# A change to a kernel

A Trainium2 kernel in Tile. Each change is traced through the code before it is run; then its result is given, and at the end why.

## The inputs

The reference program's inputs, by name, type and shape:

~~~text
x: float32 [4, 256, 256]
ctx_512: float32 [4, 64, 64]
g_xattn: float32 [4]
g_ffn: float32 [4]
L0_xattn_Wq: float32 [2048, 256]
L0_xattn_w_kc_q: float32 [16, 128, 192]
L0_xattn_w_kc_kv: float32 [16, 128, 64]
L0_xattn_W_qr: float32 [16, 192, 64]
L0_xattn_W_kr: float32 [16, 64, 64]
L0_xattn_Wo: float32 [256, 2048]
L0_ffn_gate_w: float32 [16, 256]
L0_ffn_gate_b: float32 [16]
L0_ffn_w1: float32 [16, 176, 256]
L0_ffn_b1: float32 [16, 176]
L0_ffn_w2: float32 [16, 256, 176]
L0_ffn_b2: float32 [16, 256]
L0_ffn_w3: float32 [16, 176, 256]
L0_ffn_b3: float32 [16, 176]
L0_ffn_ws1: float32 [352, 256]
L0_ffn_bs1: float32 [352]
L0_ffn_ws2: float32 [256, 352]
L0_ffn_bs2: float32 [256]
L0_ffn_ws3: float32 [352, 256]
L0_ffn_bs3: float32 [352]
L1_xattn_Wq: float32 [2048, 256]
L1_xattn_w_kc_q: float32 [16, 128, 192]
L1_xattn_w_kc_kv: float32 [16, 128, 64]
L1_xattn_W_qr: float32 [16, 192, 64]
L1_xattn_W_kr: float32 [16, 64, 64]
L1_xattn_Wo: float32 [256, 2048]
L1_ffn_w1: float32 [1024, 256]
L1_ffn_b1: float32 [1024]
L1_ffn_w2: float32 [256, 1024]
L1_ffn_b2: float32 [256]
L2_xattn_Wq: float32 [256, 256]
L2_xattn_Wkv_expand: float32 [512, 64]
L2_xattn_Wout: float32 [256, 256]
L2_ffn_weight: float32 [256, 256]
L2_ffn_bias: float32 [256]
L3_xattn_Wq: float32 [256, 256]
L3_xattn_Wkv_expand: float32 [512, 64]
L3_xattn_Wout: float32 [256, 256]
L3_ffn_gate_w: float32 [256, 8]
L3_ffn_w_gate_up: float32 [8, 256, 1024]
L3_ffn_w_down: float32 [8, 512, 256]
L3_ffn_shared_gate_up: float32 [256, 1024]
L3_ffn_shared_down: float32 [512, 256]
~~~

## The kernel

This version passes the check below. Parts that the changes do not touch are left out, as marked.

~~~python
from contextlib import ExitStack
import numpy as np
import concourse.bass as bass
import concourse.tile as tile
from concourse import mybir
from concourse.masks import make_identity
from concourse._compat import with_exitstack
F32 = mybir.dt.float32
BF16 = mybir.dt.bfloat16
F16 = mybir.dt.float16
I32 = mybir.dt.int32
U32 = mybir.dt.uint32
AF = mybir.ActivationFunctionType
ALU = mybir.AluOpType
AX = mybir.AxisListType
P = 128
B, S, D = 4, 256, 256
T = B * S
NT = T // P
TH = 512
NG = T // TH
TPG = TH // P
L, DC = 64, 64
NH, DK, CQ, CQH, R = 16, 128, 192, 96, 64
NP = NH // 2
NQ = NH // 4
EPS = 1e-5
NEG = -1e30
LOWEST = -3e38
TAKEN = 3e38
ROUND = 12582912.0
E0, F0, FC0 = 16, 176, 88
X0 = E0 + 2
K0 = 6
E3, F3 = 8, 512
K3 = 2
def _blocks(experts, keep):
    return (T * keep + experts * (P - 1)) // P
NB0, NB3 = _blocks(E0, K0), _blocks(E3, K3)
SURE0, SURE3 = 55, 20
W0U = 4 * F0
W0, W3 = W0U + 2 * D, 4 * F3 + 4 * D
BIG = E3 * W3
X0W = E0 * W0
HALF = 16384
EARLY3 = 4
HIDDEN = EARLY3 * W3
C_SLOTS = 3
FIXED = 2 * DC + 8 + 2 * E0 + E0 + 8 + 2 * E3 + 4 + NB0 + 8 + 2 * NT + 1 + L + 2 + 1
FIXED16 = P + NB0 + P + E0 * E0
@with_exitstack
def tile_flamingo(ctx: ExitStack, tc: tile.TileContext, a: dict, out: bass.AP):
    nc = tc.nc
    const = ctx.enter_context(tc.tile_pool(name="const", bufs=1))
    sb = ctx.enter_context(tc.tile_pool(name="sb", bufs=2))
    dram = ctx.enter_context(tc.tile_pool(name="dram", bufs=1, space=bass.MemoryType.DRAM))
    psum = ctx.enter_context(tc.tile_pool(name="psum", bufs=2, space=bass.MemoryType.PSUM))
    def ps_mm():
        return psum.tile([P, 512], F32, tag="mm", name="mm", bufs=4)
    def ps_wide():
        return psum.tile([P, 2, 512], F32, tag="wide", name="wide", bufs=2)
    def t4(shape, name, dtype=F32):
        return sb.tile(shape, dtype, tag="t4", name=name, bufs=6)
    def region(tag, cols, name):
        return sb.tile([P, cols], F32, tag=tag, name=name, bufs=1)
    class Carver:
        def __init__(self, *regions):
            self.left = list(regions)
        def __call__(self, shape, dtype=F32):
            n = int(np.prod(shape[1:]))
            words = n if dtype in (F32, I32) else (n + 1) // 2
            i = next(i for i, r in enumerate(self.left) if r.shape[1] >= words)
            cut = self.left[i][: shape[0], :words]
            self.left[i] = self.left[i][:, words:]
# ... lines 75 to 81 left out
    def small(shape, name, bufs=3):
        return sb.tile(shape, F32, tag=name, name=name, bufs=bufs)
    kept: dict = {}
    copies = [0]
    def evacuate(dst, src):
        copies[0] += 1
        if copies[0] % 2:
            nc.scalar.copy(dst, src)
        else:
            nc.vector.tensor_copy(dst, src)
    stream = const.tile([P, NT, D], F32, tag="x", name="x")
    x = [stream[:, t, :] for t in range(NT)]
    big = const.tile([P, BIG], F32, tag="big", name="big")
    def load_x(t, engine):
        engine.dma_start(out=x[t], in_=a["x"][t * P : (t + 1) * P, :])
    for t in range(TPG):
        load_x(t, nc.scalar if t % 2 else nc.sync)
    ident = const.tile([P, P], F32, tag="ident", name="ident")
    make_identity(nc, ident)
    ones = const.tile([P, P], F32, tag="ones", name="ones")
    nc.gpsimd.memset(ones, 1.0)
    eps = const.tile([P, 1], F32, tag="eps", name="eps")
    nc.gpsimd.memset(eps, EPS)
    def output_bias(name, src):
        c = const.tile([P, D], F32, tag="b2", name=name)
        nc.gpsimd.dma_start(out=c[: src.shape[0]], in_=src)
        return c
    fixed = const.tile([P, FIXED], F32, tag="fixed", name="fixed")
    fixed16 = const.tile([P, FIXED16], F16, tag="fixed16", name="fixed16")
    left, left16 = [fixed], [fixed16]
    def take(n, pieces=left):
        cut, pieces[0] = pieces[0][:, :n], pieces[0][:, n:]
        return cut
# ... lines 115 to 121 left out
    block = take(NB0)
    full = take(8)
# ... lines 124 to 128 left out
    place = take(P, left16)
    block16 = take(NB0, left16)
    before = take(P, left16)
    upto = take(E0 * E0, left16).rearrange("p (e f) -> p e f", e=E0)
    ones16 = const.tile([P, P], F16, tag="ones16", name="ones16")
    causal16 = const.tile([P, L], BF16, tag="causal16", name="causal16")
    ident16 = const.tile([P, P], BF16, tag="ident16", name="ident16")
    bias_0 = const.tile([96, 2 * F0], BF16, tag="bias_0", name="bias_0")
    shared_is = const.tile([96, 2], BF16, tag="shared_is", name="shared_is")
    bd_k = const.tile([P, B, P], F32, tag="bd_k", name="bd_k")
    ctxT = const.tile([DC, B, 2, L], F32, tag="ctxT", name="ctxT")
    tg = const.tile([P, 8], F32, tag="tg", name="tg")
    def whole(src, parts=P):
        def load(w):
            nc.sync.dma_start(out=w[:parts, : src.shape[1]], in_=src)
        return load
    def halves(src, n):
        def load(w):
            nc.sync.dma_start(
                out=w[:, : n * src.shape[1]].rearrange("p (c f) -> p c f", c=n),
                in_=src.rearrange("(c p) f -> p c f", p=P),
            )
        return load
    def head_attention(layer, quant):
        def load(w):
            nc.sync.dma_start(out=w[:, :1024], in_=a[f"L{layer}_q_out"])
            nc.sync.dma_start(out=w[:DC, 1024:1536], in_=a[f"L{layer}_kv"])
            if quant:
                nc.sync.dma_start(
                    out=w[:, 1536:2048].rearrange("p (c d) -> p c d", c=2),
                    in_=a["L2_weight"].rearrange("(c p) d -> p c d", p=P),
                )
        return load
# ... lines 162 to 171 left out
    at = [0, 0]
    def issue(upto=C_SLOTS):
        while at[0] < len(loads) and at[0] - at[1] < upto:
            name, load = loads[at[0]]
            w = sb.tile([P, 2048], F32, tag="C", name=f"w_{name}", bufs=C_SLOTS)
            load(w)
            loaded[name] = w
            at[0] += 1
    def used(name):
        del loaded[name]
        at[1] += 1
        issue()
    def load_experts0(lo, hi):
        w = big[:, lo * W0 : hi * W0].rearrange("p (e n) -> p e n", n=W0)
        for name, parts, at, n in (("w13", P, 0, W0U), ("w2", FC0, W0U, 2 * D)):
            nc.sync.dma_start(
                out=w[:parts, :, at : at + n],
                in_=a[f"L0_{name}"][:, lo * n : hi * n].rearrange("p (e n) -> p e n", n=n),
            )
    def load_experts3(lo, hi, after=None):
        for e in range(lo, hi):
            w = big[:, e * W3 : (e + 1) * W3]
            for name, at, n in (("w_gate_up", 0, 2), ("w_down", 4 * F3, 4)):
                src = a[f"L3_{name}"][e]
                ld = nc.sync.dma_start(
                    out=w[:, at : at + n * src.shape[1]].rearrange("p (c f) -> p c f", c=n),
                    in_=src.rearrange("(c p) f -> p c f", p=P),
                )
                if after is not None:
                    tc.add_manual_dep(
                        ld.ins,
                        after.ins.name,
                        mybir.DependencyInfo(mybir.DependencyClass.Sync, mybir.DependencyReason.DATA),
                        reason="not beside the sums' loads",
                    )
# ... lines 207 to 222 left out
    context = sb.tile([P, 512], F32, tag="low", name="context", bufs=1)
    ctx2, kvr = (context[:, i * B * DC : (i + 1) * B * DC].rearrange("p (b d) -> p b d", b=B) for i in range(2))
    nc.sync.dma_start(out=ctx2.rearrange("p b d -> p (b d)"), in_=a["ctx"])
    b2_0 = const.tile([P, D], F32, tag="b2", name="b2_0")[:X0]
    nc.sync.dma_start(out=b2_0, in_=a["L0_b2"])
    def prepare():
        work = t4([P, 1024], "work")
# ... lines 230 to 244 left out
        ps = ps_mm()
# ... lines 246 to 249 left out
        ps = ps_mm()
# ... lines 251 to 254 left out
        bias_t = sb.tile([P, 512], F32, tag="low", name="bias_t", bufs=1)[:96, : 2 * F0]
# ... lines 256 to 264 left out
        for rows in (slice(32, 64), slice(64, 96), slice(64, 96)):
# ... lines 266 to 272 left out
        for sums in (*sums0, *sums3):
            zeroed(sums[T:], zeros)
        yield
    sums0 = [dram.tile([T + P, D], F32, tag=f"sums0{i}", name=f"sums0{i}") for i in range(2)]
    sums3 = [dram.tile([T + P, D], F32, tag="sums3", name="sums3")]
    def zeroed(rows, zeros):
        nc.sync.dma_start(out=rows.rearrange("(p r) d -> p (r d)", p=P), in_=zeros[:, : rows.shape[0] * D // P])
    def tiled(rows, layer):
        order = "(p t) d -> p t d" if layer == 0 else "(t p) d -> p t d"
        return rows[:T].rearrange(order, t=NT)
    def keep_rows(sums, layer):
        for t in range(NT):
            nc.sync.dma_start(out=tiled(sums, layer)[:, t, :], in_=x[t])
    def layernorm(g):
        mv = small([P, TPG, 2], "mv")
        for i in range(TPG):
            st = small([P, 6], "st")
            nc.vector.bn_stats(st, x[g * TPG + i])
            nc.vector.bn_aggr(mv[:, i, :], st)
        rstd = small([P, TPG], "rstd")
        nc.scalar.activation(rstd, mv[:, :, 1], AF.Sqrt, bias=eps)
        nc.vector.reciprocal(rstd, rstd)
        xn = []
        for i in range(TPG):
            n = sb.tile([P, D], F32, tag="xn", name="xn", bufs=6)
            nc.vector.tensor_scalar(
                n, x[g * TPG + i], mv[:, i, 0:1], rstd[:, i : i + 1], ALU.subtract, ALU.mult
            )
            xn.append(n)
        return xn
    def transposed(tiles, dtype=F32):
        xT = sb.tile([P, 2, TH], dtype, tag="xT", name="xT", bufs=2)
        for c in range(2):
            ps = ps_mm()
            for i, n in enumerate(tiles):
                nc.tensor.transpose(ps[:, i * P : (i + 1) * P], n[:, c * P : (c + 1) * P], ident)
            evacuate(xT[:, c, :], ps)
        return xT
    def normalised():
        out = []
        for g in range(NG):
            xn = layernorm(g)
            out.append((transposed(xn), xn))
        return out
    def mm2(ps, w, xT):
        for c in range(2):
            nc.tensor.matmul(ps, w(c), xT[:, c, :], start=(c == 0), stop=(c == 1))
    def exponentials(e, src):
        groups, n = e.shape[1], e.shape[2]
        mx = sb.tile([P, 16], F32, tag="mx", name="mx", bufs=3)[:, :groups]
        nc.vector.tensor_reduce(mx, src, AX.X, ALU.max)
        nc.vector.tensor_tensor(e, src, mx.unsqueeze(2).to_broadcast([P, groups, n]), ALU.subtract)
        nc.scalar.activation(e, e, AF.Exp)
    def weights(e):
        groups, n = e.shape[1], e.shape[2]
        sm = sb.tile([P, 16], F32, tag="sm", name="sm", bufs=3)[:, :groups]
        nc.vector.tensor_reduce(sm, e, AX.X, ALU.add)
        nc.vector.reciprocal(sm, sm)
        nc.gpsimd.tensor_tensor(e, e, sm.unsqueeze(2).to_broadcast([P, groups, n]), ALU.mult)
    def softmax_inplace(e, src):
        exponentials(e, src)
        weights(e)
    def transposed_pairs(e):
        aT = t4([P, NP, P], "attnT")
        ev = e.rearrange("p h l -> p (h l)")
        for half in range(2):
            ps = ps_mm()
            for i in range(4):
                pr = half * 4 + i
                nc.tensor.transpose(ps[:, i * P : (i + 1) * P], ev[:, pr * P : (pr + 1) * P], ident)
            nc.scalar.copy(aT[:, half * 4 : half * 4 + 4, :].rearrange("p i t -> p (i t)"), ps)
        return aT
    def gated_add(t, ps, gate):
        nc.vector.scalar_tensor_tensor(x[t], ps, gate, x[t], ALU.mult, ALU.add)
    def in_flight(scores, attend, gate):
        made, outs = {}, {}
        for i in range(NT + 3):
            if i < NT:
                made[i] = scores(i)
            if i >= 3:
                gated_add(i - 3, outs.pop(i - 3)[:, :D], gate)
            if 1 <= i <= NT:
                weights(made[i - 1])
            if 2 <= i < NT + 2:
                outs[i - 2] = attend(i - 2, made.pop(i - 2))
    def in_turn(n, first, second):
        pending = None
        for i in range(n):
            made = first(i)
            if pending is not None:
                second(i - 1, pending)
            pending = made
        second(n - 1, pending)
# ... lines 366 to 440 left out
    def fold_output(w_kv, parts):
        wvo = sb.tile([P, NP, D], F32, tag="wvo", name="wvo", bufs=1)
# ... lines 443 to 464 left out
    def at_once(steps):
        while True:
            try:
                next(steps)
            except StopIteration as end:
                return end.value
    def streamed(name, cols, n):
        return [
            lambda i=i: (loaded[f"{name}{i}"][:, :cols], n, lambda: used(f"{name}{i}")) for i in range(2)
        ]
    def latents():
        t = big[:, HALF:].rearrange("p (g r t) -> p g r t", g=NG, r=NP)
        return [t[:, g] for g in range(NG)]
    def latent_attend(qcT, wvo, gate, swapped=False):
        vos: dict = {}
        def values(b):
            v = region(("wqk", "weff")[b % 2], 2048, "vo").rearrange("p (q j o) -> p q j o", q=4, j=2)
            for r in range(2):
                pss = [ps_mm() for _ in range(2)]
                for a_ in range(2):
                    for j, ps in enumerate(pss):
                        rows = slice(j * DC, (j + 1) * DC)
                        nc.tensor.matmul(
                            ps[a_ * L : (a_ + 1) * L, :],
                            bd_k[rows, b, j * L : (j + 1) * L],
                            wvo[rows, 4 * r + a_ : 4 * r + a_ + 3 : 2, :],
                            start=True,
                            stop=True,
                        )
                for j, ps in enumerate(pss):
                    evacuate(v[:, 2 * r : 2 * r + 2, (1 - j) if swapped and b >= B // 2 else j, :], ps.rearrange("p (q o) -> p q o", q=2))
            vos[b] = v.rearrange("p q j o -> p (q j) o")
        def scores(t):
            g, i = divmod(t, TPG)
            if t % 2 == 0:
                values(t // 2)
            ps = ps_wide()
            for pr in range(NP):
                q, a_ = divmod(pr, 2)
                nc.tensor.matmul(
                    ps[:, q // 2, q % 2 * 256 : (q % 2 + 1) * 256].rearrange("p (j a l) -> p j a l", j=2, a=2)[:, :, a_, :],
                    qcT[g][:, pr, i * P : (i + 1) * P],
                    bd_k[:, t // 2, :],
                    start=True,
                    stop=True,
                )
            e = t4([P, NH, L], "attn")
            exponentials(e, ps.rearrange("p a (h l) -> p (a h) l", l=L))
            return e
        def attend(t, e):
            aT, vo = transposed_pairs(e), vos[t // 2]
            ps = ps_mm()
            for s in range(NP):
                nc.tensor.matmul(ps[:, :D], aT[:, s, :], vo[:, s, :], start=(s == 0), stop=(s == NP - 1))
            return ps
        in_flight(scores, attend, gate)
    def attention0(gate):
# ... lines 522 to 524 left out
        ring = region("weff", 2048, "rotated").rearrange("p (i s t) -> p i s t", i=2, s=2)
# ... lines 526 to 586 left out
        def finished(f, g):
            for up, ps in enumerate(sums.pop((f, g))):
                last.append(nc.scalar.copy(qcT[g][:, 2 * f + up, :], ps))
# ... lines 590 to 614 left out
        tc.add_manual_dep(
# ... lines 616 to 625 left out
    def fold1():
        w_qr = loaded["L1_qr"][:CQH].rearrange("q (s h r) -> q s h r", s=2, h=NH)
        inner = t4([P, NP, DK], "inner")
        for h8 in range(2):
            w_kcT = loaded[f"L1_qk{h8}"][:CQH].rearrange("q (h s k) -> q h s k", h=NP, s=2)
            ps = ps_mm()
            for i in range(4):
                for s in range(2):
                    for j in range(2):
                        nc.tensor.matmul(
                            ps[j * R : (j + 1) * R, i * DK : (i + 1) * DK],
                            w_qr[:, s, h8 * NP + 2 * i + j, :],
                            w_kcT[:, 2 * i + j, s, :],
                            start=(s == 0),
                            stop=(s == 1),
                        )
            evacuate(inner[:, h8 * 4 : h8 * 4 + 4, :].rearrange("r i k -> r (i k)"), ps)
            used(f"L1_qk{h8}")
            yield
        used("L1_qr")
        w_kr = loaded["L1_kv"][:, NH * DC : NH * DC + NP * DC].rearrange("r (i d) -> r i d", i=NP)
        folded = t4([DK, NP, 2, DC], "folded")
        pss = [ps_mm() for _ in range(2)]
        for i in range(NP):
            for j, ps in enumerate(pss):
                rows = slice(j * R, (j + 1) * R)
                nc.tensor.matmul(
                    ps[:, i * DC : (i + 1) * DC], inner[rows, i, :], w_kr[rows, i, :], start=True, stop=True
                )
        for j, ps in enumerate(pss):
            evacuate(folded[:, :, j, :], ps.rearrange("k (i d) -> k i d", i=NP))
        folded = folded.rearrange("k i j d -> k (i j) d")
        yield
        weff = region("weff", 2048, "weff").rearrange("p (c n) -> p c n", c=2)
        for h8 in range(2):
            w_q = loaded[f"L1_wq{h8}"].rearrange("k (h d) -> k h d", h=NP)
            for c in range(2):
                ps = ps_mm()
                for i in range(NP):
                    nc.tensor.matmul(
                        ps[:, i * DC : (i + 1) * DC],
                        w_q[:, i, c * P : (c + 1) * P],
                        folded[:, h8 * NP + i, :],
                        start=True,
                        stop=True,
                    )
                evacuate(weff[:, c, h8 * 512 : (h8 + 1) * 512], ps)
                if c:
                    used(f"L1_wq{h8}")
                yield
        wvo = yield from fold_output(loaded["L1_kv"][:, : NH * DC], streamed("L1_wo", 2048, NP))
        used("L1_kv")
        return weff, wvo
    def attention1(gate):
        weff, wvo = kept.pop("fold1")
        qcT = latents()
        xT = [transposed(layernorm(0))]
        for g in range(NG):
            for pr in range(NP):
                if g == 0 and pr == NP // 2:
                    xT.append(transposed(layernorm(1)))
                ps = ps_mm()
                mm2(ps, lambda c: weff[:, c, pr * P : (pr + 1) * P], xT[g])
                evacuate(qcT[g][:, pr, :], ps)
        latent_attend(qcT, wvo, gate)
    def keys_values(layer, kbd, vbd):
        w_kv = loaded[f"L{layer}"][:DC, 1024:1536]
        nc.gpsimd.memset(vbd, 0.0)
        kbd = kbd.rearrange("p (h b i l) -> p h b i l", h=2, b=B, i=4)
        vbd = vbd.rearrange("p (b r j d) -> p b r j d", b=B, r=NP, j=2)
        for half in range(2):
            ps = ps_mm()
            kT = ps[:, : B * L].rearrange("p (b l) -> p b l", b=B)
            nc.tensor.matmul(kT, w_kv[:, half * P : (half + 1) * P], ctxT[:, :, 0, :], start=True, stop=True)
            for b in range(B):
                nc.vector.tensor_tensor(
                    kbd[:, half, b],
                    kT[:, b : b + 1, :].to_broadcast([P, 4, L]),
                    which.unsqueeze(2).to_broadcast([P, 4, L]),
                    ALU.mult,
                )
        for b in range(B):
            ps = ps_mm()
            nc.tensor.matmul(
                ps[:, :D], ctxT[:, b].rearrange("d j l -> d (j l)"), w_kv[:, D : 2 * D], start=True, stop=True
            )
            psv = ps[:, :D].rearrange("p (r j d) -> p r j d", r=NP, j=2)
            for j in range(2):
                rows = slice(j * L, (j + 1) * L)
                evacuate(vbd[rows, b, :, j, :], psv[rows, :, j, :])
        return kbd, vbd
    def attention23(layer, gate, kbd, vbd):
# ... lines 718 to 720 left out
        products, qT = [], []
        for g in range(NG):
            xT = transposed(layernorm(g))
            pss = [ps_mm() for _ in range(2)]
# ... lines 725 to 727 left out
        for pss in products:
            q = sb.tile([P, 2, TH], F32, tag="xT", name="qT", bufs=2)
# ... lines 730 to 771 left out
        def attend(t, e):
# ... lines 773 to 784 left out
            cT = sb.tile([P, 2 * P], F32, tag="xn", name="ctxTok", bufs=6)
# ... lines 786 to 795 left out
    def keyed(layer, gate):
        if layer == 2:
            values = region("wqk", 2048, "values")
            kept[2] = keys_values(2, region("weff", 2048, "kbd2"), values[:, :1024])
            kept["values"] = values[:, 1024:]
        attention23(layer, gate, *kept.pop(layer))
        if layer == 2:
            kept[3] = keys_values(3, region("wvo", 2048, "kbd3"), kept.pop("values"))
    def chosen(xT, w, n, keep, bias, gate, extra, cut):
# ... lines 805 to 835 left out
        cw = sb.tile([P, NT, X0], F32, tag="cw", name="cw", bufs=1)[:, :, : n + extra]
# ... lines 837 to 849 left out
        return cw, gated, mask
    def placed(mask, n, keep, nb, stride, number, cut, keeping):
        order = [cut([P, NT, 8 + n]) for _ in range(2)]
        for o in order:
# ... lines 854 to 858 left out
        ps = ps_mm()
        pos_ps = ps[:, : (NT + 1) * n].rearrange("p (t e) -> p t e", e=n)
        nc.tensor.matmul(pos_ps, before, m16, start=True, stop=False)
        for j in range(1, NT + 1):
            nc.tensor.matmul(pos_ps[:, j:, :], ones16, m16[:, : NT + 1 - j, :], start=False, stop=(j == NT))
        step, at = 1, 0
# ... lines 865 to 907 left out
        hit = [cut([P, NT, P], F16) for _ in range(2)]
        val = [cut([P, NT, nb], F16) for _ in range(2)]
        ps = ps_mm()
        src = ps[:, :nb]
        for k in range(keep):
# ... lines 913 to 927 left out
            yield
        none = cut([P, nb])
        scatter = keeping([P, nb], I32)
        gather = keeping([P, nb], I32)
        nc.vector.tensor_scalar(none, src, 0.0, spare, ALU.is_equal, ALU.mult)
        nc.vector.scalar_tensor_tensor(scatter, src, -1.0, none, ALU.add, ALU.add)
        nc.vector.tensor_scalar(gather, scatter, T - 1, None, ALU.bitwise_and)
        passed = own.rearrange("p k m -> p (k m)").bitcast(F16)[:, : nb * n].rearrange("p (b e) -> p b e", e=n)
        expert = keeping([P, nb])
        offset = keeping([1, nb], I32)
        used_blocks = keeping([1, 1], I32)
        nc.vector.tensor_copy(used_blocks, ends[0:1, n - 1 : n])
        nc.vector.tensor_tensor(
            passed,
            block[:, :nb].unsqueeze(2).to_broadcast([P, nb, n]),
            ends.unsqueeze(1).to_broadcast([P, nb, n]),
            ALU.is_ge,
        )
        nc.vector.tensor_reduce(expert, passed, AX.X, ALU.add)
        nc.vector.tensor_scalar(expert, expert, n - 1.0, None, ALU.min)
        nc.vector.tensor_scalar(offset, expert[0:1], float(stride), None, ALU.mult)
        return gather, scatter, expert, offset, used_blocks
    def stored(normal, layer, n):
        xd = dram.tile([T, D + n], F32, tag=f"xd{layer}", name=f"xd{layer}")
        for g, xn in enumerate(normal):
            for i, n in enumerate(xn):
                t = g * TPG + i
                nc.sync.dma_start(out=tiled(xd, layer)[:, t, :D], in_=n)
        return xd
    def with_weights(xd, layer, gated):
        nc.sync.dma_start(out=tiled(xd, layer)[:, :, D:], in_=gated)
    class Experts:
        def __init__(self, route, xd, n, nb, stride, width, chunk, sums, w, bias, hTs, between):
            self.gather, self.scatter, self.expert, self.offset, self.used = route
            self.xd, self.experts, self.nb, self.stride = xd, n, nb, stride
            self.width, self.chunk, self.n = width, chunk, width // chunk
            self.sums, self.w, self.bias, self.hTs = sums, w, bias, hTs
            self.between = between
            self.ring = [sb.tile([P, 4, D], F32, tag="xT", name="ring", bufs=2) for _ in range(2)]
            self.weight: dict = {}
            self.xs: dict = {}
            self.at: dict = {}
            self.st: dict = {}
        def fetch(self, b):
            xs = sb.tile([P, D + self.experts], F32, tag="xn", name="xs", bufs=6)
            nc.gpsimd.indirect_dma_start(
                out=xs,
                out_offset=None,
                in_=self.xd,
                in_offset=bass.IndirectOffsetOnAxis(ap=self.gather[:, b : b + 1].bitcast(U32), axis=0),
            )
            self.xs[b] = xs
        def turn(self, b):
            st = t4([P, 1024], "blk")
            ps = ps_mm()
            for c in range(2):
                nc.tensor.transpose(ps[:, c * P : (c + 1) * P], self.xs[b][:, c * P : (c + 1) * P], ident)
            nc.vector.tensor_copy(st[:, :D], ps[:, :D])
            n = self.experts
            own = small([P, E0], "own")
            w = self.weight[b] = small([P, 1], "weight", 4)
            nc.vector.scalar_tensor_tensor(
                own[:, :n],
                block[:, :n],
                self.expert[:, b : b + 1],
                self.xs.pop(b)[:, D:],
                ALU.is_equal,
                ALU.mult,
                accum_out=w,
            )
            self.st[b] = st
            self.at[b] = nc.tensor.value_load(
                self.offset[0:1, b : b + 1], min_val=0, max_val=self.stride * (self.w.shape[1] // self.stride - 1)
            )
        def up(self, b):
# ... lines 1003 to 1005 left out
            if self.bias is not None:
# ... lines 1007 to 1017 left out
                gate, lin = ps[:, 0, :n], ps[:, 0, n : 2 * n]
            else:
                for c in range(2):
                    for k in range(2):
# ... lines 1022 to 1029 left out
            nc.scalar.activation(s, gate, AF.Silu)
            nc.vector.scalar_tensor_tensor(s, lin, self.weight.pop(b), s, ALU.mult, ALU.mult)
        def turn_hidden(self, b):
            st, f = self.st[b], self.chunk
            ps = ps_mm()
            for j in range(self.n):
                nc.tensor.transpose(ps[:f, j * P : (j + 1) * P], st[:, D + j * f : D + (j + 1) * f], ident)
            hT = self.hTs(st, b)
            nc.scalar.copy(hT, ps[:f, : self.n * P])
            self.st[b] = st, hT
        def down(self, b):
            (st, hT), r = self.st.pop(b), self.at.pop(b) + 4 * self.width
            ps = ps_mm()
            for j in range(self.n):
                nc.tensor.matmul(
                    ps[:, :D],
                    hT[:, j * P : (j + 1) * P],
                    self.w[: self.chunk, bass.ds(r + j * D, D)],
                    start=(j == 0),
                    stop=(j == self.n - 1),
                )
            y = self.ring[b // 4 % 2][:, b % 4, :]
            if b % 2:
                nc.vector.tensor_copy(y, ps[:, :D])
            else:
                nc.scalar.copy(y, ps[:, :D])
            nc.gpsimd.indirect_dma_start(
                out=self.sums[b % len(self.sums)],
                out_offset=bass.IndirectOffsetOnAxis(ap=self.scatter[:, b : b + 1].bitcast(U32), axis=0),
                in_=y,
                in_offset=None,
                compute_op=ALU.add,
            )
        def run(self, sure):
            self.blocks(0, sure, self.between)
            used = nc.values_load(self.used, min_val=0, max_val=self.nb)
            with tc.If(used > sure):
                self.blocks(sure, self.nb, lambda i: None)
        def blocks(self, first, last, between):
            for b in range(first, min(first + 4, last)):
                self.fetch(b)
            for i in range(first, last + 2):
                if i + 4 < last:
                    self.fetch(i + 4)
                if i < last:
                    self.turn(i)
                if i >= first + 2:
                    self.turn_hidden(i - 2)
                if first < i <= last:
                    self.up(i - 1)
                if i >= first + 2:
                    self.down(i - 2)
                between(i)
    def in_three(n, first, second, third):
        for i in range(n + 2):
            for k, f in enumerate((first, second, third)):
                if 0 <= i - k < n:
                    f(i - k)
    def ffn0(gate):
        normal = normalised()
        xT = [xt for xt, _ in normal]
        xd = stored([xn for _, xn in normal], 0, E0)
        work, places = big[:, X0W : BIG - 400], Carver(big[:, BIG - 400 :])
        cut = Carver(work)
        route: list = []
        def routing():
            cw, gated, mask = yield from chosen(xT, gate0, E0, K0, gate0_b, gate, 2, cut)
            route.append(cw)
            with_weights(xd, 0, gated)
            route.append((yield from placed(mask, E0, K0, NB0, W0, number0, cut, places)))
        steps = routing()
        next(steps)
# ... lines 1102 to 1104 left out
        def up(t):
# ... lines 1106 to 1111 left out
            for c in range(2):
                for j in range(2):
                    nc.tensor.matmul(
                        ps[:, j, : 2 * F0], xT[g][:, c, i * P : (i + 1) * P], s13[:, j, c, :], start=False, stop=(c == 1)
                    )
            st = t4([P, 1024], "shared")
            s = st[:, : 2 * F0].rearrange("p (j f) -> p j f", j=2)
            nc.scalar.activation(s, ps[:, :, :F0], AF.Silu)
            nc.vector.tensor_tensor(s, ps[:, :, F0 : 2 * F0], s, ALU.mult)
            held[t] = st
            next(steps, None)
        def turn(t):
            ps = ps_mm()
            for j in range(4):
                nc.tensor.transpose(ps[:FC0, j * P : (j + 1) * P], held[t][:, j * FC0 : (j + 1) * FC0], ident)
            nc.scalar.copy(held[t][:FC0, 512:], ps[:FC0])
            next(steps, None)
        def down(t):
            hT = held.pop(t)[:FC0, 512:]
            ps = ps_mm()
            for j in range(4):
# ... lines 1133 to 1135 left out
            pt = ps_mm()
            nc.tensor.transpose(pt[:X0, :P], route[0][:, t, :], ident)
            cwT = sb.tile([P, D], F32, tag="xn", name="cwT", bufs=6)[:X0, :P]
            nc.scalar.copy(cwT, pt[:X0, :P])
            nc.tensor.matmul(ps[:, :D], cwT, b2_0, start=False, stop=True)
            gated_add(t, ps[:, :D], gate)
        in_three(NT, up, turn, down)
        for _ in steps:
            pass
        used("L0_s13")
        used("L0_s2")
        keep_rows(sums0[0], 0)
        placing = route[1]
        expert = placing[2]
        choice = places([96, NB0], BF16)
        nc.vector.tensor_scalar(choice, expert[:96], expert_of, None, ALU.is_equal)
        def hTs(st, b):
            return st[:FC0, 432:688]
        fold = fold1()
        ended = []
        ternary = ternary1()
        def between(i):
            if i % 3 == 2 and not ended:
                try:
                    next(fold)
                except StopIteration as end:
                    ended.append(end.value)
            if i > 32 and ended:
                next(ternary, None)
        moe = Experts(placing, xd, E0, NB0, W0, F0, FC0, sums0, big[:, : E0 * W0], (bias_0, choice), hTs, between)
        moe.run(SURE0)
        kept["fold1"] = ended[0]
        for t in range(NT):
            if t % TPG == 0:
                tiles = slice(t, t + TPG)
                nc.sync.dma_start(out=stream[:, tiles, :], in_=tiled(sums0[0], 0)[:, tiles, :])
                more = t4([P, TPG, D], "more")
                nc.scalar.dma_start(out=more, in_=tiled(sums0[1], 0)[:, tiles, :])
            if t % 2 == 0:
                two, its = slice(t, t + 2), slice(t % TPG, t % TPG + 2)
                done = nc.vector.tensor_tensor(stream[:, two, :], stream[:, two, :], more[:, its, :], ALU.add)
        load_experts3(0, EARLY3, done)
        for _ in ternary:
            pass
    def ffn3(gate):
        normal = normalised()
        xT = [xt for xt, _ in normal]
        xd = stored([xn for _, xn in normal], 3, E3)
        cut = Carver(*(region(tag, 2048, "scratch3") for tag in ("weff", "wqk")))
        route: list = []
        def routing():
            _, gated, mask = yield from chosen(xT, gate3, E3, K3, None, gate, 0, cut)
            with_weights(xd, 3, gated)
            route.append((yield from placed(mask, E3, K3, NB3, W3, number3, cut, cut)))
        steps = routing()
        next(steps)
        gu = loaded["L3_sgu"].rearrange("p (c k n) -> p c k n", c=2, k=2)
        dn = loaded["L3_sd"][:, :1024].rearrange("p (f o) -> p f o", f=4)
        held: dict = {}
        def up(t):
            g, i = divmod(t, TPG)
            ps = ps_wide()
            for c in range(2):
                for k in range(2):
                    nc.tensor.matmul(
                        ps[:, k, :], xT[g][:, c, i * P : (i + 1) * P], gu[:, c, k, :], start=(c == 0), stop=(c == 1)
                    )
            st = t4([P, 1024], "shared")
            s = st[:, :F3]
            nc.scalar.activation(s, ps[:, 0, :], AF.Silu)
            nc.vector.tensor_tensor(s, ps[:, 1, :], s, ALU.mult)
            held[t] = st
            next(steps, None)
        def turn(t):
            ps = ps_mm()
            for j in range(4):
                nc.tensor.transpose(ps[:, j * P : (j + 1) * P], held[t][:, j * P : (j + 1) * P], ident)
            nc.scalar.copy(held[t][:, 512:], ps)
            next(steps, None)
        def down(t):
            hT = held.pop(t)[:, 512:]
            ps = ps_mm()
            for j in range(4):
                nc.tensor.matmul(ps[:, :D], hT[:, j * P : (j + 1) * P], dn[:, j, :], start=(j == 0), stop=(j == 3))
            gated_add(t, ps[:, :D], gate)
        in_three(NT, up, turn, down)
        for _ in steps:
            pass
        used("L3_sgu")
        used("L3_sd")
        keep_rows(sums3[0], 3)
        hidden = region("wvo", 2048, "hidden3")
        def hTs(st, b):
            return hidden[:, (b % 4) * 512 : (b % 4 + 1) * 512]
        moe = Experts(route[0], xd, E3, NB3, W3, F3, P, sums3, big, None, hTs, lambda i: None)
        moe.run(SURE3)
    def ternary(k):
        return loaded[f"L1_w{k}"][:, :1024].bitcast(BF16)
    def three_terms(terms, v, rest):
        nc.scalar.copy(terms[0], v)
        nc.gpsimd.tensor_tensor(rest, v, terms[0], ALU.subtract)
        nc.vector.tensor_copy(terms[1], rest)
        nc.vector.tensor_tensor(terms[2], rest, terms[1], ALU.subtract)
    def ternary1():
        n = D * 1024
        sums = small([P, 2], "sums", 1)
        for k in range(2):
            part = small([P, 16], "part", 2)
            for i in range(4):
                nc.vector.tensor_reduce(
                    part[:, i * 4 : (i + 1) * 4],
                    loaded[f"L1_w{k + 1}"][:, i * 512 : (i + 1) * 512].rearrange("p (a b) -> p a b", a=4),
                    AX.X,
                    ALU.add,
                    apply_absolute_value=True,
                )
                yield
            nc.vector.tensor_reduce(sums[:, k : k + 1], part, AX.X, ALU.add)
        ps = ps_mm()
        nc.tensor.matmul(ps[:, :2], ones, sums, start=True, stop=True)
        thr = small([P, 2], "thr", 1)
        nthr = small([P, 2], "nthr", 1)
        nc.vector.tensor_scalar(thr, ps[:, :2], 1.0 / n, 0.7, ALU.mult, ALU.mult)
        nc.vector.tensor_scalar(nthr, thr, -1.0, None, ALU.mult)
        for k in range(2):
            for i in range(4):
                v = loaded[f"L1_w{k + 1}"][:, i * 512 : (i + 1) * 512]
                low = sb.tile([P, 512], F32, tag="low", name="low", bufs=1)
                nc.vector.tensor_scalar(low, v, nthr[:, k : k + 1], None, ALU.is_le)
                nc.vector.scalar_tensor_tensor(
                    ternary(k + 1)[:, i * 512 : (i + 1) * 512], v, thr[:, k : k + 1], low, ALU.is_ge, ALU.subtract
                )
                yield
    def ffn1(gate):
# ... lines 1270 to 1273 left out
        def inputs(g):
            two = sb.tile([P, 2, 2, TH], BF16, tag="xT", name="xT", bufs=2)
# ... lines 1276 to 1309 left out
        def down(g, terms):
            for i in range(TPG):
# ... lines 1312 to 1321 left out
                y = sb.tile([P, D], F32, tag="xn", name="y", bufs=6)
# ... lines 1323 to 1328 left out
    def quantised(q, v, inv):
        nc.vector.tensor_scalar(q, v, inv, ROUND, ALU.mult, ALU.add)
        nc.vector.tensor_scalar(q, q, ROUND, 127.0, ALU.subtract, ALU.min)
        nc.vector.tensor_scalar(q, q, -128.0, None, ALU.max)
    def ffn2(gate):
# ... lines 1334 to 1347 left out
        ps = ps_mm()
# ... lines 1349 to 1355 left out
        ps = ps_mm()
        nc.tensor.matmul(ps[:, :D], ones, diag.rearrange("p c o -> p (c o)"), start=True, stop=True)
        evacuate(wsb, ps[:, :D])
        for g in range(NG):
            xn = layernorm(g)
            xs = small([P, TPG], "xs")
            xi = small([P, TPG], "xi")
            for i, n in enumerate(xn):
                nc.vector.tensor_reduce(xs[:, i : i + 1], n, AX.X, ALU.max, apply_absolute_value=True)
            nc.vector.tensor_scalar(xs, xs, 1.0 / 127.0, 1e-12, ALU.mult, ALU.max)
            nc.vector.reciprocal(xi, xs)
            for i, n in enumerate(xn):
                quantised(n, n, xi[:, i : i + 1])
            xqT = transposed(xn, BF16)
            for i in range(TPG):
# ... lines 1371 to 1375 left out
                y = sb.tile([P, D], F32, tag="xn", name="y", bufs=6)
                nc.vector.scalar_tensor_tensor(y, ps[:, :D], xs[:, i : i + 1], wsb, ALU.mult, ALU.mult)
                nc.vector.tensor_tensor(y, y, bias_2, ALU.add)
                gated_add(g * TPG + i, y, gate)
    steps = [
        attention0,
        ffn0,
        attention1,
        ffn1,
        lambda gate: keyed(2, gate),
        ffn2,
        lambda gate: keyed(3, gate),
        ffn3,
    ]
    for i, step in enumerate(steps):
        k = 4 * (i % 2) + i // 2
        step(tg[:, k : k + 1])
    for i in range(4):
        rows = slice(i * T // 4, (i + 1) * T // 4)
        to, of = (v[rows].rearrange("(p r) d -> p (r d)", r=4) for v in (out, sums3[0]))
        engine = nc.scalar if i % 2 else nc.sync
        engine.dma_start(out=to, in_=of)
def _rope(length, dim):
    f32 = np.float32
    inv = f32(1.0) / np.power(f32(10000.0), np.arange(0, dim, 2, dtype=f32) / f32(dim))
    f = np.arange(length, dtype=f32)[:, None] * inv[None, :].astype(f32)
    return np.repeat(np.sin(f), 2, axis=-1), np.repeat(np.cos(f), 2, axis=-1)
def _halves(w):
    return w.reshape(2, P, -1).transpose(1, 0, 2).reshape(P, -1)
def _layout(i):
    a = {
        "x": i["x"].reshape(T, D),
        "ctx": np.tile(i["ctx_512"].transpose(1, 0, 2).reshape(L, -1), (2, 1)),
# ... lines 1409 to 1412 left out
    a["ropeq"] = np.stack([np.tile(ropeq[:64], (2, 1, 1, 1)), np.tile(ropeq[64:], (4, 1, 1, 1))], axis=1)
# ... lines 1414 to 1416 left out
    ropek = np.tile(np.stack([cos, sin], axis=1), (2, 1, 1))
# ... lines 1418 to 1453 left out
    a["L0_b13"] = np.tile(np.pad(np.concatenate([b1, b3], axis=1), ((0, 32 - X0), (0, 0))), (3, 1))
# ... lines 1455 to 1469 left out
def _fixed(i, ropek):
    row = np.arange(P)[:, None]
# ... lines 1472 to 1494 left out
    def beside(parts, dtype):
        parts = [p.reshape(P, -1) if p.ndim > 1 else np.tile(p, (P, 1)) for p in parts]
        return np.concatenate(parts, axis=1).astype(dtype)
    return beside(wide, np.float32), beside(narrow, np.float16)
def kernel(**inputs):
# ... lines 1500 to 1504 left out
    aps = {
        k[3:]: nc.dram_tensor(k, v.shape, mybir.dt.from_np(v.dtype), kind="ExternalInput").ap()
        for k, v in arrays.items()
    }
    out = nc.dram_tensor("out_dram", (T, D), F32, kind="ExternalOutput").ap()
# ... lines 1510 to 1514 left out
~~~

## The check

Each version is built for the chip and then run in the instruction-level simulator with its race detector on. The run must end, and the outputs must be finite and agree with the reference within bounds. A version can fail by a data race, a semaphore race, a deadlock, NaN or inf, wrong values, a read of memory that it has not written, or a refusal by the build. The simulator fills memory that was never written with NaN and refuses most reads of bytes that still belong to an earlier tile. Tile gives a tile its slot at its first write; tiles of one tag take their slots in the order in which the code first writes them, while other ready work may be reordered; a deadlock over slots is found when the kernel is built. The race detector takes semaphore waits and drains, with what follows from them, as order. Queue order serves between TensorE's matmuls and transposes, except in the row-tile case below; on another engine it does not order a compute instruction's write after an earlier compute instruction's read, whatever the distance. It also counts as data races, when nothing orders them, two engines on one PSUM bank and 32-partition quadrant, reads included; two matmuls from different row tiles of one tiling mode into one bank and quadrant; and two Pool instructions in which different Q7 cores both read or both write the same 16 partitions, the cores being counted from each operand's start partition. A wait on an engine's compute instruction covers its earlier compute instructions. Most reads of SBUF or PSUM bytes last written under another tensor's name are refused, padding included.

## Change 1, to the kernel above

~~~diff
--- before.py
+++ after.py
@@ -38,6 +38,7 @@
     return (T * keep + experts * (P - 1)) // P
 NB0, NB3 = _blocks(E0, K0), _blocks(E3, K3)
 SURE0, SURE3 = 55, 20
+HOT0, HOT3 = 3, 1
 W0U = 4 * F0
 W0, W3 = W0U + 2 * D, 4 * F3 + 4 * D
 BIG = E3 * W3
@@ -678,6 +679,7 @@
         return weff, wvo
     def attention1(gate):
         weff, wvo = kept.pop("fold1")
+        ternary = ternary1()
         qcT = latents()
         xT = [transposed(layernorm(0))]
         for g in range(NG):
@@ -687,6 +689,9 @@
                 ps = ps_mm()
                 mm2(ps, lambda c: weff[:, c, pr * P : (pr + 1) * P], xT[g])
                 evacuate(qcT[g][:, pr, :], ps)
+                next(ternary, None)
+        for _ in ternary:
+            pass
         latent_attend(qcT, wvo, gate)
     def keys_values(layer, kbd, vbd):
         w_kv = loaded[f"L{layer}"][:DC, 1024:1536]
@@ -957,12 +962,14 @@
     def with_weights(xd, layer, gated):
         nc.sync.dma_start(out=tiled(xd, layer)[:, :, D:], in_=gated)
     class Experts:
-        def __init__(self, route, xd, n, nb, stride, width, chunk, sums, w, bias, hTs, between):
+        def __init__(self, route, xd, n, nb, stride, width, chunk, sums, w, bias, hTs, between, rows, hot, room):
             self.gather, self.scatter, self.expert, self.offset, self.used = route
             self.xd, self.experts, self.nb, self.stride = xd, n, nb, stride
             self.width, self.chunk, self.n = width, chunk, width // chunk
             self.sums, self.w, self.bias, self.hTs = sums, w, bias, hTs
             self.between = between
+            self.rows, self.hot, self.room = rows, hot, room
+            self.hits: dict = {}
             self.ring = [sb.tile([P, 4, D], F32, tag="xT", name="ring", bufs=2) for _ in range(2)]
             self.weight: dict = {}
             self.xs: dict = {}
@@ -1048,11 +1055,16 @@
                     start=(j == 0),
                     stop=(j == self.n - 1),
                 )
-            y = self.ring[b // 4 % 2][:, b % 4, :]
+            y = t4([P, 1024], "extra")[:, :D] if b >= self.sure else self.ring[b // 4 % 2][:, b % 4, :]
             if b % 2:
                 nc.vector.tensor_copy(y, ps[:, :D])
             else:
                 nc.scalar.copy(y, ps[:, :D])
+            if b >= self.sure - self.hot:
+                self.hits[b] = self.hit(b), y
+                if b >= self.sure:
+                    self.add([self.hits.pop(b)])
+                return
             nc.gpsimd.indirect_dma_start(
                 out=self.sums[b % len(self.sums)],
                 out_offset=bass.IndirectOffsetOnAxis(ap=self.scatter[:, b : b + 1].bitcast(U32), axis=0),
@@ -1060,11 +1072,38 @@
                 in_offset=None,
                 compute_op=ALU.add,
             )
-        def run(self, sure):
+        def hit(self, b):
+            base, step = self.rows
+            row, at = small([P, 1], "row"), small([P, NT], "at")
+            nc.vector.tensor_copy(row, self.scatter[:, b : b + 1])
+            nc.vector.tensor_scalar(at, base, row, -1.0 / step, ALU.subtract, ALU.mult)
+            h = self.room(b)
+            nc.vector.tensor_tensor(
+                h,
+                place.unsqueeze(1).to_broadcast([P, NT, P]),
+                at.unsqueeze(2).to_broadcast([P, NT, P]),
+                ALU.is_equal,
+            )
+            return h
+        def add(self, hits, done=lambda t: None):
+            for t in range(0, NT, 2):
+                ps = ps_mm()
+                for u in range(2):
+                    for i, (h, y) in enumerate(hits):
+                        nc.tensor.matmul(
+                            ps[:, u * D : (u + 1) * D], h[:, t + u, :], y, start=(i == 0), stop=(i == len(hits) - 1)
+                        )
+                two = stream[:, t : t + 2, :]
+                nc.vector.tensor_tensor(two, ps.rearrange("p (u d) -> p u d", u=2), two, ALU.add)
+                done(t)
+        def run(self, sure, collect, done=lambda t: None):
+            self.sure = sure
             self.blocks(0, sure, self.between)
+            collect()
             used = nc.values_load(self.used, min_val=0, max_val=self.nb)
             with tc.If(used > sure):
                 self.blocks(sure, self.nb, lambda i: None)
+            self.add(list(self.hits.values()), done)
         def blocks(self, first, last, between):
             for b in range(first, min(first + 4, last)):
                 self.fetch(b)
@@ -1142,8 +1181,6 @@
         in_three(NT, up, turn, down)
         for _ in steps:
             pass
-        used("L0_s13")
-        used("L0_s2")
         keep_rows(sums0[0], 0)
         placing = route[1]
         expert = placing[2]
@@ -1153,30 +1190,39 @@
             return st[:FC0, 432:688]
         fold = fold1()
         ended = []
-        ternary = ternary1()
         def between(i):
-            if i % 3 == 2 and not ended:
+            if i == 3:
+                used("L0_s13")
+                used("L0_s2")
+            if i > 4 and i % 4 == 1 and not ended:
                 try:
                     next(fold)
                 except StopIteration as end:
                     ended.append(end.value)
-            if i > 32 and ended:
-                next(ternary, None)
-        moe = Experts(placing, xd, E0, NB0, W0, F0, FC0, sums0, big[:, : E0 * W0], (bias_0, choice), hTs, between)
-        moe.run(SURE0)
+        added = []
+        def collect():
+            more = [t4([P, TPG, D], "more") for _ in range(NG)]
+            groups = [slice(g * TPG, (g + 1) * TPG) for g in range(NG)]
+            for g in range(NG):
+                nc.sync.dma_start(out=stream[:, groups[g], :], in_=tiled(sums0[0], 0)[:, groups[g], :])
+            for g in range(NG):
+                nc.sync.dma_start(out=more[g], in_=tiled(sums0[1], 0)[:, groups[g], :])
+            for t in range(0, NT, 2):
+                two, its = slice(t, t + 2), slice(t % TPG, t % TPG + 2)
+                added.append(
+                    nc.vector.tensor_tensor(stream[:, two, :], stream[:, two, :], more[t // TPG][:, its, :], ALU.add)
+                )
+        def room(b):
+            if b >= SURE0:
+                return t4([P, NT, P], "hit")
+            return work[:, (b - SURE0 + HOT0) * 1024 :][:, :1024].rearrange("p (t q) -> p t q", t=NT)
+        rows = block[:, :NT], float(NT)
+        moe = Experts(
+            placing, xd, E0, NB0, W0, F0, FC0, sums0, big[:, : E0 * W0], (bias_0, choice), hTs, between, rows, HOT0, room
+        )
+        moe.run(SURE0, collect)
         kept["fold1"] = ended[0]
-        for t in range(NT):
-            if t % TPG == 0:
-                tiles = slice(t, t + TPG)
-                nc.sync.dma_start(out=stream[:, tiles, :], in_=tiled(sums0[0], 0)[:, tiles, :])
-                more = t4([P, TPG, D], "more")
-                nc.scalar.dma_start(out=more, in_=tiled(sums0[1], 0)[:, tiles, :])
-            if t % 2 == 0:
-                two, its = slice(t, t + 2), slice(t % TPG, t % TPG + 2)
-                done = nc.vector.tensor_tensor(stream[:, two, :], stream[:, two, :], more[:, its, :], ALU.add)
-        load_experts3(0, EARLY3, done)
-        for _ in ternary:
-            pass
+        load_experts3(0, EARLY3, added[-1])
     def ffn3(gate):
         normal = normalised()
         xT = [xt for xt, _ in normal]
@@ -1227,8 +1273,32 @@
         hidden = region("wvo", 2048, "hidden3")
         def hTs(st, b):
             return hidden[:, (b % 4) * 512 : (b % 4 + 1) * 512]
-        moe = Experts(route[0], xd, E3, NB3, W3, F3, P, sums3, big, None, hTs, lambda i: None)
-        moe.run(SURE3)
+        def collect():
+            for t in range(NT):
+                engine = nc.scalar if t % 2 else nc.sync
+                engine.dma_start(out=x[t], in_=tiled(sums3[0], 3)[:, t, :])
+        def done(t):
+            engine = nc.scalar if t % 4 else nc.sync
+            rows = slice(t * P, (t + 2) * P)
+            engine.dma_start(out=out[rows].rearrange("(t p) d -> p t d", p=P), in_=stream[:, t : t + 2, :])
+        moe = Experts(
+            route[0],
+            xd,
+            E3,
+            NB3,
+            W3,
+            F3,
+            P,
+            sums3,
+            big,
+            None,
+            hTs,
+            lambda i: None,
+            (full, 1.0),
+            HOT3,
+            lambda b: t4([P, NT, P], "hit"),
+        )
+        moe.run(SURE3, collect, done)
     def ternary(k):
         return loaded[f"L1_w{k}"][:, :1024].bitcast(BF16)
     def three_terms(terms, v, rest):
@@ -1390,11 +1460,6 @@
     for i, step in enumerate(steps):
         k = 4 * (i % 2) + i // 2
         step(tg[:, k : k + 1])
-    for i in range(4):
-        rows = slice(i * T // 4, (i + 1) * T // 4)
-        to, of = (v[rows].rearrange("(p r) d -> p (r d)", r=4) for v in (out, sums3[0]))
-        engine = nc.scalar if i % 2 else nc.sync
-        engine.dma_start(out=to, in_=of)
 def _rope(length, dim):
     f32 = np.float32
     inv = f32(1.0) / np.power(f32(10000.0), np.arange(0, dim, 2, dtype=f32) / f32(dim))
~~~

### Trace

1. The hunks in order.
   - `HOT0, HOT3 = 3, 1` are new constants.
   - `attention1` now runs `ternary1` (tags `part`, `sums`, `thr`, `nthr`, `low`, one `mm` bank, weights `L1_w1` and `L1_w2`).
   - `Experts` gains `rows`, `hot`, `room`, `hits`.
   - `down` sends late blocks to `hit` instead of the scatter; y comes from `t4` for `b >= self.sure`.
   - `hit` and `add` are new (tags `row`, `at`, a 1024-column f32 one-hot, `mm` banks, `stream`).
   - `run` calls `collect` before the If and `add` after it.
   - `ffn0` moves two `used` calls to `between(3)`, spaces `fold` out, and reads the sums in `collect`.
   - `ffn3` reads the sums into `x` and writes `out` from `stream`; the closing copy of `sums3` to `out` goes.

2. `ternary1` in `attention1`. The first `next` comes after `kept.pop("fold1")`, so `fold1` has released all its `C` tiles, the same state in which the old `ternary` began. The generator yields 4+4 times for the reductions and 8 for the thresholds, 16 in all. The loop makes 2*8=16 `next` calls and `for _ in ternary` ends it. The local name `ternary` does not disturb `ternary(k + 1)`, which binds in the outer function. Its in-place write for i=0 puts 512 bf16 into words 0..255 while `v` is words 0..511; i=1 writes words 256..511 and reads 512..1023. No unread input is lost. The `low` tile is used and released per trip, with no holder visible here.

3. Does `fold` still finish before `kept["fold1"] = ended[0]`? The first phase runs i=0..56. The condition gives i=5,9,...,53: 13 calls. Printed yields in `fold1`: 2, 1, 4, so 7, plus those of `fold_output`, whose lines are partly left out. It may yield up to 5 times and still end at the 13th call. The printed lines do not settle it; two streamed parts filling `[P, 8, 256]`, with two yields a part, would make 12 calls.

4. The moved `used`. `fold` starts at i=5 and the two slots are given back at i=3, so `L1_qr` and `L1_qk0` are requested by then. `loaded` holds the same entries as formerly at i=2. The last readers of `L0_s13` and `L0_s2` come earlier in program order, so the new DMAs wait only on finished work.

5. `hit`, layer 0. Blocks 52, 53, 54 take it, and so does each b>=55 in the If. `row` is int32 converted to f32, at most 1151, exact. `at` = (base - row) * (-1/8) = (row - t)/8 with base 0..7. Row r of layer 0 is p*8+t by `"(p t) d -> p t d"`, so equality with `place` gives p. A spare row, if `spare` leads to T+p, gives (1024+p-t)/8: an integer only from 128 up, no match. `block` as 0..n-1 agrees with its use in `turn` against `self.expert`. That `place` is 0..127 in each partition fits the `hit` cut in `placed`, but `_fixed` is partly left out.

6. `hit`, layer 3. `at` = row - full[t], and row is t*128+p, so `full` must be 0,128,...,896. Its contents stand in unprinted lines. Counting how many of these a load exceeds gives its number of blocks, with eight values for 1024 tokens, so that reading is natural; it is not proved. Spare rows then give at least 1024-896=128, no match.

7. Operands. The `tensor_tensor` takes f16 `place` and f32 `at`, both in SBUF; the Trainium skill's VectorE page has it compute in fp32. `row` is a [P,1] f32 scalar pointer beside an immediate. The matmul takes h[:, t+u, :] as K=128 slots by 128 tokens and y [128, 256], both f32; the output of 256 columns stays in one bank.

8. PSUM in `add`. For u=0 the group runs start to stop over columns 0..255, then u=1 starts in the same bank. Does the second start harm the first half? The Trainium skill's PSUM page says it clears bits, not data, and the first group has already stopped. With three hits the order is u=0: i=0,1,2, then u=1: i=0,1,2; never interleaved. The vector add reads one PSUM operand and `two` from SBUF, within the one-PSUM-input limit.

9. Where the layer 0 one-hots live. X0W=16*1216=19456, BIG=24576, `work` is 19456..24176. `room` takes offsets 0, 1024, 2048, so 19456..22528. Expert weights end at 19456; gather, scatter, expert, offset and choice are in `places` from 24176. The routing scratch in `work` is finished before the blocks, after `for _ in steps`. The name remains `big`, and all 1024 columns are written before `add` reads them. `latents()` overwrites 16384.. in `attention1`, after `add` in program order on tracked accesses.

10. The held y. Blocks 52..54 sit in ring[1] slots 0..2; block 19 of layer 3 in ring[0] slot 3. Blocks in the If use `extra`, so no ring slot is overwritten. Earlier ring uses (44..46, and 11) are scattered out, and the overwrite waits on that DMA's read as ever.

11. `t4` with six slots. In the layer 3 If, the hit of block 19 is held; at down(i-2) there are st(i), st(i-1), possibly st(i-2), `extra` and the new hit: 1+3+2=6 at most. st(i-2) needs no later tile to release it, since its hidden part went to `hidden3`. In layer 0 nothing is held across the If in `t4`, so 5. `collect` takes two `more` tiles after the blocks, and the adds free them. No cycle of slots forms.

12. Sums and order. Blocks below 52 scatter into `sums0[b % 2]`; `collect` reads both after them and writes `stream`. Later blocks add to `stream` directly: each b>=55 once, popped from `hits`, then the three hot ones after the If. No block is dropped or counted twice, whether the If is taken or not. The `sums3` path is the same with block 19.

13. Manual dependency. `load_experts3(0, EARLY3, added[-1])` names an add before the If, while the loads follow it. Formerly both followed the If. Data dependencies such as the ring's also cross it; whether a manual edge does so equally is builder behaviour, not shown. Weight reads in columns 0..12288 inside the If are tracked accesses of `big`.

14. Output. `done(t)` for t=0,2,4,6 writes rows t*128..t*128+255 as `(t p) d`, matching x[t]; all 1024 rows are covered, each after its own add. The removed final copy has no remaining reader of its result.

15. Weighing. No printed line yields a fault. The riskiest new access is the held hit and y read after the If, closed by `t4(...) if b >= self.sure` and by `room`'s disjoint slices. Residual doubt lies in the values of `full`, the number of yields in `fold_output`, and the edge across the If. The forecast is a pass, with wrong values or a build stop as the lesser outcomes.

Verdict before the run: it passes the check (chance of passing: 75 in 100).

### Result

The version deadlocked.

~~~text
DeadlockException: Deadlock detected!
Tile blk_8157 (needed by I-8144, BassTileConditionalBlock from kernel.py::1104) is waiting for a slot of tag 't4' of pool 'sb' (bufs=6); only 1 of that tag's slots is held (by hit_8120), but this control-flow block can't start until as many are free as its body uses.
If the tiles on a line above must be live at the same time, raise bufs= for their tag or give some of them another tag.
  line 1575, in kernel: with tile.TileContext(nc) as tc:
~~~

## Trying a fix

The message says that the conditional block I-8144 cannot start: its body needs as many free `t4` slots as it uses, and `hit_8120` holds one of six. Only layer 3 can hold a hit there: block 19 passes `b >= self.sure - self.hot`, and the added `lambda b: t4([P, NT, P], "hit")` puts its one-hot in `t4`. `self.add(list(self.hits.values()), done)` reads it after the If. The body's `blk`, `extra` and `hit` tiles cycle through all six slots. Step 11 counted simultaneously live tiles, not slots that must be free at entry. One repair is storage outside the body's tags. Tag `C` qualifies: the If takes none, and the layer's weights are finished by `used("L3_sd")`. Layer 0 already keeps its held hits in `work`; the held y stays in `ring`.

~~~diff
--- before.py
+++ after.py
@@ -1297,5 +1297,9 @@
             (full, 1.0),
             HOT3,
-            lambda b: t4([P, NT, P], "hit"),
+            lambda b: t4([P, NT, P], "hit")
+            if b >= SURE3
+            else sb.tile([P, 2048], F32, tag="C", name="hit3", bufs=C_SLOTS)[:, :1024].rearrange(
+                "p (t q) -> p t q", t=NT
+            ),
         )
         moe.run(SURE3, collect, done)
~~~

Block 19's hit leaves `t4`, so all six slots can be free when the If starts. It takes 1024 of 2048 columns in an existing `C` slot, adding no space, and writes every column it reads. The left-out load list likely ends with `L3_sd`, so no later load competes for the slot. A hidden fault may remain in the values of `full` or the manual edge across layer 0's If; a pass is still likelier. Chance of passing: 77 in 100.

The patched version passed the check.

The run confirms that moving block 19's one-hot out of `t4` cures the deadlock; nothing ran on a chip. It adds no order between blocks and keeps the whole change, at the price of a `C` slot of which half the columns are used. That no later load wants the slot rests on left-out lines, as the forecast's "likely" says. Raising `bufs` for `t4`, which the message offers, was not tried.

## Why change 1 failed

The rule is in the message: a conditional block can't start until as many slots are free as its body uses. `NB3` is (2048 + 1016) // 128 = 23, so the body handles blocks 20, 21 and 22, and the printed lines write nine `t4` tiles there. Here `hit_8120`, whose last reader follows the block, cannot be released first, so each waits for the other. Before the change every block scattered its y, and no printed `t4` tile written before the If was read after it.

On a chip. The build stops while the instructions are being ordered, so no program exists and nothing reaches a chip.

The trace in hindsight. Step 11 went wrong. It counted "1+3+2=6 at most" and concluded "No cycle of slots forms". That counts tiles live at one moment inside the body, as though the block could start around a held one. The printed code showed the parts: nine `t4` tiles written in the body, six slots, and a `t4` tile whose reader `self.add(...)` follows the `with`. Its finding for layer 0, that nothing in `t4` is held across the If, holds.

Step 15's "No printed line yields a fault" is false for the same reason. It also closed the held one-hot with "`room`'s disjoint slices", which holds for layer 0 only, since layer 3 passed the `t4` lambda. The patched version leaves untouched the other doubts, `full`, `fold_output` and the manual edge, and it passed with them.

To carry over. When a change keeps a tile live from before a `tc.If` to a reader after it, check whether the body takes tiles of the same tag, and compare the slots left free at entry with the slots that the whole body uses, which can be all of the tag's `bufs`, not with its live tiles at one moment.
